# A change to a kernel

A Trainium2 kernel in raw Bass. Each change is traced through the code before it is run; then its result is given, and at the end why.

## The inputs

From the reference program:

~~~python
kernel_name = 'mk_adaln_d1_jaxref_r8_f70f1d'
~~~

The reference program's inputs, by name, type and shape:

~~~text
L0_attn_q: float32 [16, 256, 128]
L0_attn_Wq: float32 [128, 128]
L0_attn_bq: float32 [128]
L0_attn_Wk: float32 [128, 128]
L0_attn_bk: float32 [128]
L0_attn_Wv: float32 [128, 128]
L0_attn_bv: float32 [128]
L0_attn_Wo: float32 [128, 128]
L0_attn_bo: float32 [128]
L0_attn_rel_table: float32 [129, 8]
L0_ffn_rw1: float32 [128, 512]
L0_ffn_rb1: float32 [512]
L0_ffn_rw2: float32 [512, 8]
L0_ffn_rb2: float32 [8]
L0_ffn_w1: float32 [8, 128, 512]
L0_ffn_b1: float32 [8, 512]
L0_ffn_w2: float32 [8, 512, 128]
L0_ffn_b2: float32 [8, 128]
L0_c: float32 [16, 128]
L0_wmod: float32 [128, 768]
~~~

## The kernel

This version passes the check below. Parts that the changes do not touch are left out, as marked.

~~~python
import concourse.bass as bass
from concourse import mybir
from contextlib import ExitStack
B, S, E = 16, 256, 128
H, D = 16, 8
REL = 64
HID, EXP = 512, 8
EPS = 1e-5
TT = B * S // 128
JB = S // 128
FP = mybir.dt.float32
FR = mybir.dt.float32r
U32 = mybir.dt.uint32
ALU = mybir.AluOpType
ACT = mybir.ActivationFunctionType
AX = mybir.AxisListType
def rep(ap, axis, n):
    shape = list(ap.shape)
    shape.insert(axis, n)
    return ap.unsqueeze(axis).broadcast_to(shape)
HG = H // 4
PAIRS = H // 2
STEPS = B * PAIRS
AHEAD = 6
SLOTS = 8
STAGES = 4
RINGS = 4
RW = 3 * REL
PITCH = 320
BASES = (2 * REL - 1, 0)
COLS = (0, S - RW)
FIRST = slice(0, 4)
REST = slice(4, TT)
LAST = 4
LATE = B - 2
START = 7
M_SLOTS = ((("q23", 1),), (("logits", -3), ("v", 1)), (("k01", 1),), (("k23", 1),),
           (("y", -1), ("nh", 2)), (("u01", -2),), (("u23", -2),), (("q01", 2),))
X_SLOTS = ((), (), (("rows", -3),), (("turn", -2),), (("back", -2),), (), (("t", -1),), (("rank", -3),))
BY_ACT = ("y", "nh", "back")
M_OF, X_OF = {}, {}
M_DONE, X_DONE = {}, {}
# ... lines 43 to 58 left out
def so_far(done, b, p):
    n = PAIRS * b + p + 1
    at = n // PAIRS, n % PAIRS
    return done[at] if at in done else done["end"]
CT = 512
CHUNKS = B * S // CT
CK = CT // 128
EARLY = slice(0, 2 * CK)
LATER = slice(2 * CK, TT)
HK = HID // 128
TOKENS = B * S
ET = 384
EK = ET // 128
MOST = -(-TOKENS // ET)
AREA = TOKENS + ET
ROW = E + 1
JOBS = (2 * TOKENS + EXP * (ET - 1)) // ET
UNUSED = EXP * AREA
NO_ROW = 2 * TOKENS
def program(nc, q, Wq, bq, Wk, bk, Wv, bv, Wo, bo, rel, rw1, rb1, rw2, rb2, w1, b1, w2, b2, c,
            wmod, out):
    x_v = q.rearrange("b (n p) e -> p (b n) e", p=128)
    out_v = out.rearrange("b (n p) e -> p (b n) e", p=128)
    with ExitStack() as ctx:
        def sb(name, shape, dt=FP):
            return ctx.enter_context(nc.sbuf_tensor(name, shape, dt))
        X = sb("X", [128, TT, E])
        ident = sb("ident", [128, 128])
        modT = sb("modT", [128, 6, B])
        mv = sb("mv", [128, TT, 2])
        rstd = sb("rstd", [128, TT])
# ... lines 90 to 93 left out
        b1T = sb("b1T", [128, EXP, HK])
        b2T = sb("b2T", [128, EXP])
        rows = sb("rows", [128, 2, RINGS, 2, ROW])
        slot_u = sb("slot_u", [128, 2, TT], U32)
        earlier = sb("earlier", [128, TT + 1, EXP])
        ones = sb("ones", [128, 128])
        p2 = sb("p2", [128, TT])
        firstrow = sb("firstrow", [128, JOBS], U32)
        expert = sb("expert", [128, JOBS], U32)
        fill = sb("fill", [128, EK, ROW])
        slots_d = nc.dram_tensor("slots_d", (UNUSED + ET, ROW), FP, kind="Internal").ap()
        filled = ctx.enter_context(nc.semaphore("filled"))
        sent = [ctx.enter_context(nc.semaphore(f"sent{k}")) for k in range(RINGS)]
# ... lines 107 to 110 left out
                 (b1T[:], b1.rearrange("x (k p) -> p x k", p=128)),
                 (b2T[:], b2.rearrange("x p -> p x"))]
        pairs_d = nc.dram_tensor("pairs_d", (EXP, 2, 128, 2, HID), FP, kind="Internal").ap()
        attention(nc, x_v, X, ident, modT, mv, rstd, Wq, bq, Wk, bk, Wv, bv, Wo, bo, rel, c, wmod,
                  ahead, rw1_s, rb1T, rw2_s, rb2T, w1, w2, pairs_d, rows, slot_u, earlier, ones,
                  slots_d, sent, p2, firstrow, expert, fill, filled)
        mixture(nc, X, ident, modT, pairs_d, b1T, b2T, out_v, slots_d, sent, p2, firstrow, expert, filled)
def past(engine, semaphore, count):
    if not isinstance(count, int) or count > 0:
        engine.wait_ge(semaphore, count)
def shifted(b, p, n):
    return b + (p + n) // PAIRS, (p + n) % PAIRS
def before(b, p):
    return shifted(b, p, -1)
def shifted_hg(b, g):
    return b + g // HG, g % HG
def attention(nc, x_v, X, ident, modT, mv, rstd, Wq, bq, Wk, bk, Wv, bv, Wo, bo, rel, c, wmod,
              ahead, rw1_s, rb1T, rw2_s, rb2T, w1, w2, pairs_d, rows, slot_u, earlier, ones,
              slots_d, sent, p2, firstrow, expert, fill, filled):
    ctx = ExitStack()
    with ctx:
        def t(name, shape, dt=FP):
            return ctx.enter_context(nc.sbuf_tensor(name, shape, dt))
        dist_d = nc.dram_tensor("dist_d", (SLOTS, 2, 2, 128, PITCH), FP, kind="Internal").ap()
        dist_rows = dist_d.rearrange("s h q i c -> s i (h q) c")
        dist_flat = dist_d.rearrange("s h q i c -> s q h (i c)")
        Wqk_in = t("Wqk_in", [128, 2, E])
        Wqk = t("Wqk", [128, 2, H, 4, D])
        b_in = t("b_in", [1, 2, E])
        b_row = t("b_row", [1, 2, H, 4, D])
# ... lines 141 to 162 left out
        tmp = t("tmp", [128, TT])
        nrm = t("nrm", [128, 2, E])
        hT = t("hT", [128, S])
        xqk = t("xqk", [128, 4, 2, S])
        part = t("part", [128, 2, S], FR)
        Qst = t("Qst", [128, 2, HG, S], FR)
        Kst = t("Kst", [128, 2, HG, S], FR)
        V = t("V", [128, 2, JB, HG, 4, HG, D])
        stage = t("stage", [128, STAGES, 2, 2, RW])
        bias = t("bias", [128, SLOTS, 2, 2, S])
        NS = t("NS", [128, 2, 2, 2, S])
        nmax = t("nmax", [128, 2, 4])
        P = t("P", [128, 2, 2, 2, S])
        lsum = t("lsum", [128, 2, 2, 4, HG])
        linv = t("linv", [128, 2, 4, HG])
        linvD = t("linvD", [128, 2, 4, HG, D])
        PT = t("PT", [128, 2, 4, 2 * S])
        lrow = t("lrow", [128, S])
        zeros = t("zeros", [128, PITCH - RW])
        ctxT = t("ctxT", [128, S])
# ... lines 183 to 203 left out
        both = t("both", [128, 4, EXP])
# ... lines 205 to 207 left out
        v12 = t("v12", [128, 2, TT])
# ... lines 209 to 223 left out
        first_f = t("first_f", [128, JOBS])
        def pt(name, shape):
            return ctx.enter_context(nc.psum_tensor(name, shape, FP))
        psS = pt("psS", [128, 2, 512])
        psD = pt("psDist", [128, 2, 512])
        psT = pt("psT", [128, 2, 512])
        psO = pt("psO", [128, 512])
        psM = pt("psM", [128, 512])
        spare = psD[:, :, 2 * RW:2 * RW + 128]
        def sm(name):
            return ctx.enter_context(nc.semaphore(name))
        c_in, x_first, x_rest, wmod_in, qk_in, b_rows_in, weights_in, rel_in, ahead_in, cleared, pads_zero = (
            sm("c_in"), sm("x_first"), sm("x_rest"), sm("wmod_in"), sm("qk_in"), sm("b_rows_in"),
            sm("weights_in"), sm("rel_in"), sm("ahead_in"), sm("cleared"),
# ... lines 238 to 264 left out
        W_DMAS = 1 + 4 + 4 + 1
        def pad(engine, experts):
            engine.wait_ge(table, 1)
            for x in experts:
                n = engine.value_load(cnt_u[0:1, x:x + 1], min_val=0, max_val=TOKENS)
                engine.dma_start(slots_d[bass.ds(n + AREA * x, ET), :].rearrange("(p k) e -> p k e", p=128),
                                 fill[:]).then_inc(filled, 16)
        block = ctx.enter_context(nc.Block())
        @block.sync
        def _(sp):
            sp.dma_start(relB[:], rel[128:129, :]).then_inc(rel_in, 16)
            sp.dma_start(c_s[:], c).then_inc(c_in, 16)
            sp.dma_start(X[:, FIRST, :], x_v[:, FIRST, :]).then_inc(x_first, 16)
            for k, v in enumerate((bq, bk)):
                sp.dma_start(b_in[:, k, :], v.rearrange("(a e) -> a e", a=1)).then_inc(b_rows_in, 16)
# ... lines 280 to 291 left out
            def write(b, n):
                sp.wait_ge(dist_out, PAIRS * b + n + 1)
                past(sp, bias_in[n], 32 * b)
                sp.dma_start(dist_rows[n, :, :, 0:RW],
                             stage[:, n % STAGES, :, :, :].rearrange("p h q c -> p (h q) c")).then_inc(written[n], 16)
            def read(b, n):
                sp.wait_ge(written[n], 16 * b + 16)
                past(sp, max_done, 4 * (PAIRS * b + n) - 4 * SLOTS + 4)
                for q in range(2):
                    at = BASES[q]
                    src = dist_flat[n, q][:, at:at + 128 * (PITCH - 1)].rearrange("h (i c) -> i h c", c=PITCH - 1)
                    sp.dma_start(bias[:, n, :, q, COLS[q]:COLS[q] + RW], src[:, :, 0:RW]).then_inc(bias_in[n], 16)
            def load_piece(n):
                past(sp, pair_done, n)
                x, k = n // 2, n % 2
                src = w2[x].rearrange("(k p) e -> p k e", p=128) if k else w1[x].rearrange("p (k e) -> p k e", k=HK)
                sp.dma_start(raw[:].rearrange("p (k e) -> p k e", k=HK), src).then_inc(raw_in, 16)
            def store_piece(n):
                sp.wait_ge(pair_done, n + 1)
                sp.dma_start(pairs_d[n // 2, n % 2], pair[:].bitcast(FP)).then_inc(pair_out, 16)
# ... lines 312 to 345 left out
            def then(i):
                i.then_inc(pool_link, 1)
                links["n"] += 1
                pool.wait_ge(pool_link, links["n"])
# ... lines 350 to 358 left out
            def normalise(b):
                at = slice(2 * b, 2 * b + 2)
                then(pool.tensor_tensor(nrm[:], X[:, at, :], mv[:, at, 0:1].broadcast_to([128, 2, E]), ALU.subtract))
                pool.tensor_tensor(nrm[:], nrm[:], rep(rstd[:, at], 2, E), ALU.mult).then_inc(nrm_done, 1)
            def split_piece(n):
                pool.wait_ge(raw_in, 16 * n + 16)
                past(pool, pair_out, 16 * n)
                pool.tensor_tensor(pair[:, 0, :], raw[:], one[:], ALU.mult).then_inc(pair_high, 1)
                pool.wait_ge(pair_high, n + 1)
                pool.tensor_tensor(pair[:, 1, :], raw[:], pair[:, 0, :].bitcast(FP), ALU.subtract)\
                    .then_inc(pair_done, 1)
# ... lines 370 to 396 left out
            def widen(b):
                pool.wait_ge(linv_done, b + 1)
                past(pool, ctx_full, b)
                pool.tensor_copy(linvD[:].rearrange("p q a g d -> p (q a g) d"),
                                 rep(linv[:].rearrange("p q a g -> p (q a g)"), 2, D)).then_inc(linv_wide, 1)
# ... lines 402 to 413 left out
            def mix(r, half):
                pool.wait_ge(squashed, 2 * r + half + 1)
                at = slice(2 * half, 2 * half + 2)
                pool.tensor_tensor(th[:, at, :], z[:, at, :], th[:, at, :], ALU.mult).then_inc(mix_done, 1)
            def fill_rows(r):
                pool.wait_ge(x_act, so_far(X_DONE, r + 2, 4)[2])
                pool.tensor_copy(rows[:, 1, r % RINGS, :, 0:E], rows[:, 0, r % RINGS, :, 0:E])
                pool.tensor_copy(rows[:, :, r % RINGS, :, E:ROW].rearrange("p j k a -> p j (k a)"),
                                 token[:, :, 2 * r:2 * r + 2]).then_inc(moved, 1)
            def send(r):
                pool.wait_ge(slotted, r // 2 + 1)
                pool.wait_ge(moved, r + 1)
                for j in range(2):
                    for k in range(2):
                        n = 2 * r + k
                        pool.indirect_dma_start(
                            out=slots_d,
                            out_offset=bass.IndirectOffsetOnAxis(ap=slot_u[:, j, n:n + 1], axis=0),
                            in_=rows[:, j, r % RINGS, k, :], in_offset=None).then_inc(sent[r % RINGS], 16)
# ... lines 433 to 507 left out
            def gather(b, p):
                s = PAIRS * b + p
                for h in range(2):
                    act.wait_ge(turned, 2 * s + h + 1)
                    if p % 2 == 0 and h == 0:
                        past(act, values_done, HG * b + p // 2 - 1)
                    act.activation(PT[:, (p // 2) % 2, 2 * (p % 2) + h, :], psT[:, h, :], ACT.Copy)\
                        .then_inc(pt_done, 1)
# ... lines 516 to 523 left out
            def squash(r, half):
                act.wait_ge(m_dve, so_far(M_DONE, r + 2, 5 + half)[1])
                at = slice(2 * half, 2 * half + 2)
                act.activation(th[:, at, :], z[:, at, :], ACT.Tanh, scale=0.5).then_inc(squashed, 1)
            def sums(b):
                act.wait_ge(ctx_full, b + 1)
                past(act, ctx_done, b)
                act.activation(lrow[:], psO[:, S:2 * S], ACT.Copy).then_inc(lrow_done, 1)
            def back(r):
                past(act, sent[r % RINGS], 64 * (r // RINGS))
                act.activation(rows[:, 0, r % RINGS, :, 0:E], spare, ACT.Copy).then_inc(x_act, 1)
# ... lines 535 to 655 left out
            def spare_taken(b, p):
                past(pe, x_dve, X_DONE[b, p][1])
                past(pe, x_act, X_DONE[b, p][2])
# ... lines 659 to 708 left out
            def spread_l(b):
                pe.wait_ge(linv_wide, b + 1)
                for q in range(2):
                    mm = pe.transpose(psO[:, S + 128 * q:S + 128 * q + 128],
                                      linvD[:, q, :, :, :].rearrange("p a g d -> p (a g d)"), ident[:])
                mm.then_inc(ctx_full, 1)
# ... lines 715 to 759 left out
        def _(dve):
            linked = {"n": 0}
            def then(i):
                i.then_inc(link, 1)
                linked["n"] += 1
                dve.wait_ge(link, linked["n"])
# ... lines 766 to 833 left out
            def first(name, n, b, bank):
                dve.wait_ge(job_full, n + 1)
                take(name, b, bank).then_inc(job_done, 1)
# ... lines 837 to 853 left out
            def put_out(n, bank):
                p = n % PAIRS
                dve.wait_ge(dist_done, n + 1)
                if n >= STAGES:
                    dve.wait_ge(written[(n - STAGES) % SLOTS], 16 * ((n - STAGES) // SLOTS) + 16)
                dve.tensor_copy(stage[:, p % STAGES, :, :, :],
                                bank[:, :, 0:2 * RW].rearrange("p h (q c) -> p h q c", q=2)).then_inc(dist_out, 1)
            def moments(first, last):
                for n in range(first, last):
                    i = dve.bn_stats(stats[:, n, :], X[:, n, :])
                return i
# ... lines 865 to 905 left out
            def inverses(b):
                dve.wait_ge(exp_done, 4 * PAIRS * (b + 1))
                past(dve, linv_wide, b)
                dve.reciprocal(linv[:], lsum[:, b % 2, :, :, :]).then_inc(linv_done, 1)
            def context(b):
                dve.wait_ge(lrow_done, b + 1)
                if b > 0:
                    dve.wait_ge(m_full, so_far(M_DONE, b, 4)[0])
                dve.tensor_tensor(ctxT[:], psO[:, 0:S], lrow[:], ALU.mult).then_inc(ctx_done, 1)
            def halve():
                dve.wait_ge(ahead_in, 16 * len(ahead))
                dve.tensor_scalar(rw2_s[:], rw2_s[:], 0.5, None, ALU.mult).then_inc(halved, 1)
                dve.wait_ge(consts_done, 1)
                dve.tensor_scalar(least[:], until[:], 0.0, 1.2e-38, ALU.is_le, ALU.mult)
                dve.memset(places[:, 0:1], 0.0)
                then(dve.memset(places[:, 1:2], 1.0))
            def mix(r, half):
                dve.wait_ge(squashed, 2 * r + half + 1)
                at = slice(2 * half, 2 * half + 2)
                dve.tensor_tensor(th[:, at, :], z[:, at, :], th[:, at, :], ALU.mult).then_inc(mix_late, 1)
# ... lines 926 to 946 left out
            def moments_again(r):
                dve.wait_ge(x_dve, so_far(X_DONE, r + 1, 6)[1])
                past(dve, norm2_done, r)
                for k in range(2):
                    i = dve.bn_stats(stats2[:, k, :], X[:, 2 * r + k, :])
                i.then_inc(measured, 1)
            def variance(r):
                dve.wait_ge(measured, 2 * r + 1)
                for k in range(2):
                    i = dve.bn_aggr(mv2[:, k, :], stats2[:, k, :])
                i.then_inc(measured, 1)
            def slots(m, n):
                if n == 0:
                    dve.wait_ge(x_dve, so_far(X_DONE, 2 * m + 4, 7)[1])
                    dve.tensor_reduce(slot_f[:], slot_c[:], AX.X, ALU.add).then_inc(slot_link, 1)
                else:
                    dve.wait_ge(slot_link, m + 1)
                    dve.tensor_copy(slot_u[:, :, 4 * m:4 * m + 4], slot_f[:]).then_inc(slotted, 1)
# ... lines 965 to 977 left out
                def link_up(n):
                    if chosen_m is not None and 3 <= p <= 5:
                        choose(chosen_m, 3 * (p - 3) + n)
                    elif slotted_m is not None and p == 0 and n < 2:
                        slots(slotted_m, n)
# ... lines 983 to 1039 left out
            dve.tensor_scalar(ex[:], ex[:], float(EXP - 1), None, ALU.min)
            then(dve.tensor_scalar(first_f[:], first_f[:], float(UNUSED), None, ALU.min))
            dve.tensor_copy(expert[:], ex[:])
            dve.tensor_copy(firstrow[:], first_f[:])
            then(dve.tensor_tensor(vals[:], chosen[:], rep(logit[:], 1, 2), ALU.mult))
            then(dve.tensor_reduce(v12[:], vals[:], AX.X, ALU.add))
            dve.tensor_tensor(p2[:], v12[:, 1, :], v12[:, 0, :], ALU.subtract)
def statistics(then, dve, X, mv, stats, tiles):
    for n in range(tiles.start, tiles.stop):
        i = dve.bn_stats(stats[:, n, :], X[:, n, :])
    then(i)
    for n in range(tiles.start, tiles.stop):
        i = dve.bn_aggr(mv[:, n, :], stats[:, n, :])
    then(i)
def inverse(then, dve, rstd, mv, tmp, tiles):
    then(dve.reciprocal(rstd[:, tiles], rstd[:, tiles]))
    newton(then, dve, rstd[:, tiles], mv[:, tiles, 1], tmp[:, tiles])
def newton(then, dve, r, v, tmp):
    then(dve.tensor_tensor(tmp, r, r, ALU.mult))
    then(dve.tensor_tensor(tmp, tmp, v, ALU.mult))
    then(dve.tensor_scalar(tmp, tmp, -0.5, 1.5, ALU.mult, ALU.add))
    then(dve.tensor_tensor(r, r, tmp, ALU.mult))
def mixture(nc, X, ident, modT, pairs_d, b1T, b2T, out_v, slots_d, sent, p2, firstrow, expert, filled):
    with ExitStack() as ctx:
        def t(name, shape, dt=FP):
            return ctx.enter_context(nc.sbuf_tensor(name, shape, dt))
        def sm(name):
            return ctx.enter_context(nc.semaphore(name))
        results_d = nc.dram_tensor("results_d", (2 * TOKENS, E), FP, kind="Internal").ap()
        p1 = t("p1", [128, TT])
        y = t("y", [128, 2, EK, E])
        row_u = t("row_u", [128, JOBS, EK], U32)
        y_sent = [sm("y_sent0"), sm("y_sent1")]
        experts(nc, ident, slots_d, results_d, pairs_d, b1T, b2T, firstrow, expert, y, row_u, sent,
                filled, y_sent)
        combine(nc, X, ident, modT, results_d, p1, p2, y_sent, out_v)
def experts(nc, ident, slots_d, results_d, pairs_d, b1T, b2T, firstrow, expert, y, row_u, sent,
            filled, y_sent):
    with ExitStack() as ctx:
        def t(name, shape, dt=FP):
            return ctx.enter_context(nc.sbuf_tensor(name, shape, dt))
        def pt(name, shape):
            return ctx.enter_context(nc.psum_tensor(name, shape, FP))
        def sm(name):
            return ctx.enter_context(nc.semaphore(name))
        x = t("x", [128, 2, EK, ROW])
        wUp = t("wUp", [128, 2, 2, HID], FR)
        wDown = t("wDown", [128, 2, 2, HID], FR)
        xH = t("xH", [128, 2, ET], FR)
        xL = t("xL", [128, 2, ET], FR)
        F = t("F", [128, HK, ET])
        FH = t("FH", [128, 2, HK, ET], FR)
        FL = t("FL", [128, 2, HK, ET], FR)
        yT = t("yT2", [128, 2, ET])
        psX = pt("psX", [128, 512])
        psH = pt("psH", [128, 2, 512])
        psD = pt("psD", [128, 2, 512])
        psY = pt("psY", [128, 2, 512])
        x_in = [sm("x_in0"), sm("x_in1")]
        up_in = [sm("up_in0"), sm("up_in1")]
        down_in = [sm("down_in0"), sm("down_in1")]
        x_turned, x_high, x_low, rows_known = sm("x_turned"), sm("x_high"), sm("x_low"), sm("rows_known")
        up, silu, high, low, down, y_biased, y_turned, y_rows = (
            sm("up"), sm("silu"), sm("high"), sm("low"), sm("down"), sm("y_biased"), sm("y_turned"),
            sm("y_rows"))
        block = ctx.enter_context(nc.Block())
        def of_tile(engine, j):
            return engine.value_load(expert[0:1, j:j + 1], min_val=0, max_val=EXP - 1)
        def arrivals(j):
            return 16 * (j // 2) + 16
        @block.sync
        def _(sp):
            def load_x(j):
                past(sp, x_turned, j - 1)
                past(sp, rows_known, j - 1)
                n = sp.value_load(firstrow[0:1, j:j + 1], min_val=0, max_val=UNUSED)
                sp.dma_start(x[:, j % 2, :, :], slots_d[bass.ds(n, ET), :].rearrange(
                    "(p k) e -> p k e", p=128)).then_inc(x_in[j % 2], 16)
            def load_w(j, n, w, used, count, arrived):
                e = of_tile(sp, j)
                past(sp, used, count)
                sp.dma_start(w[:, j % 2, :, :].bitcast(FP), pairs_d[bass.ds(e, 1), n].rearrange("a p s h -> p (a s) h"))\
                    .then_inc(arrived[j % 2], 16)
            for k in range(RINGS):
                sp.wait_ge(sent[k], 16 * 4 * B // RINGS)
            sp.wait_ge(filled, 16 * (EXP + 1))
            load_x(0)
            load_w(0, 0, wUp, up, 0, up_in)
            load_x(1)
            load_w(0, 1, wDown, down, 0, down_in)
            for n, w, arrived in ((0, wUp, up_in), (1, wDown, down_in)):
                load_w(1, n, w, up, 0, arrived)
            for j in range(2, JOBS + 2):
                if j < JOBS:
                    load_x(j)
                if 2 <= j - 1 < JOBS:
                    load_w(j - 1, 0, wUp, up, HK * (j - 2), up_in)
                if 2 <= j - 2 < JOBS:
                    load_w(j - 2, 1, wDown, down, j - 3, down_in)
        @block.gpsimd
        def _(pool):
            def send(j):
                pool.wait_ge(y_rows, j + 1)
                for k in range(EK):
                    pool.indirect_dma_start(
                        out=results_d,
                        out_offset=bass.IndirectOffsetOnAxis(ap=row_u[:, j, k:k + 1], axis=0),
                        in_=y[:, j % 2, k, :], in_offset=None, bounds_check=2 * TOKENS - 1,
                        oob_is_err=False).then_inc(y_sent[j % 2], 16)
            for j in range(JOBS):
                send(j)
        @block.scalar
        def _(act):
            def split_x(j):
                act.wait_ge(x_turned, j + 1)
                past(act, up, HK * (j - 1))
                act.activation(xH[:, j % 2, :], psX[:, 0:ET], ACT.Copy).then_inc(x_high, 1)
            def rows(j):
                act.wait_ge(y_turned, j + 1)
                past(act, y_sent[j % 2], 16 * EK * (j // 2))
                act.activation(y[:, j % 2, :, :], psY[:, j % 2, 0:ET].rearrange("p (k e) -> p k e", k=EK),
                               ACT.Copy).then_inc(y_rows, 1)
            def unit(j, k, e):
                act.wait_ge(up, HK * j + k + 1)
                past(act, low, HK * (j - 1) + k + 1)
                act.activation(F[:, k, :], psH[:, k % 2, 0:ET], ACT.Silu,
                               bias=b1T[:, bass.ds(e, 1), k:k + 1].rearrange("p a k -> p (a k)"))\
                    .then_inc(silu, 1)
            def split_f(j, k):
                act.wait_ge(silu, HK * j + k + 1)
                if k == 0:
                    past(act, down, j - 1)
                act.activation(FH[:, j % 2, k, :], F[:, k, :], ACT.Copy).then_inc(high, 1)
            split_x(0)
            for j in range(JOBS + 2):
                if j < JOBS:
                    e = of_tile(act, j)
                    for k in range(HK):
                        unit(j, k, e)
                        if k == 1 and j + 1 < JOBS:
                            split_x(j + 1)
                        if k > 0:
                            split_f(j, k - 1)
                    split_f(j, HK - 1)
                if j >= 2:
                    rows(j - 2)
        @block.tensor
        def _(pe):
            def turn_x(j):
                pe.wait_ge(x_in[j % 2], arrivals(j))
                past(pe, x_high, j)
                past(pe, x_low, j)
                for k in range(EK):
                    mm = pe.transpose(psX[:, 128 * k:128 * k + 128], x[:, j % 2, k, 0:E], ident[:])
                mm.then_inc(x_turned, 1)
            def turn_y(j):
                pe.wait_ge(y_biased, j + 1)
                past(pe, y_rows, j - 1)
                for i in range(EK):
                    at = slice(128 * i, 128 * i + 128)
                    mm = pe.transpose(psY[:, j % 2, at], yT[:, j % 2, at], ident[:])
                mm.then_inc(y_turned, 1)
            def go_up(j, k):
                if k == 0:
                    pe.wait_ge(up_in[j % 2], arrivals(j))
                    pe.wait_ge(x_low, j + 1)
                past(pe, silu, HK * j + k - 1)
                par, at = j % 2, slice(128 * k, 128 * k + 128)
                out = psH[:, k % 2, 0:ET]
                pe.matmul(out, wUp[:, par, 0, at], xH[:, par, :], start=True, stop=False)
                pe.matmul(out, wUp[:, par, 0, at], xL[:, par, :], start=False, stop=False)
                pe.matmul(out, wUp[:, par, 1, at], xH[:, par, :], start=False, stop=True).then_inc(up, 1)
            def go_down(j):
                pe.wait_ge(down_in[j % 2], arrivals(j))
                pe.wait_ge(low, HK * j + HK)
                past(pe, y_biased, j - 1)
                par = j % 2
                out = psD[:, par, 0:ET]
                for k in range(HK):
                    at = slice(128 * k, 128 * k + 128)
                    pe.matmul(out, wDown[:, par, 0, at], FH[:, par, k, :], start=(k == 0), stop=False)
                    pe.matmul(out, wDown[:, par, 0, at], FL[:, par, k, :], start=False, stop=False)
                    mm = pe.matmul(out, wDown[:, par, 1, at], FH[:, par, k, :], start=False, stop=(k == HK - 1))
                mm.then_inc(down, 1)
            turn_x(0)
            for j in range(JOBS + 2):
                if j < JOBS:
                    for k in range(HK):
                        go_up(j, k)
                        if k == 1 and j + 1 < JOBS:
                            turn_x(j + 1)
                if j >= 2:
                    turn_y(j - 2)
                if 0 <= j - 1 < JOBS:
                    go_down(j - 1)
        @block.vector
        def _(dve):
            def split_x(j):
                dve.wait_ge(x_high, j + 1)
                past(dve, up, HK * (j - 1))
                dve.tensor_copy(row_u[:, j, :], x[:, j % 2, :, E:ROW].rearrange("p k a -> p (k a)"))\
                    .then_inc(rows_known, 1)
                dve.tensor_tensor(xL[:, j % 2, :], psX[:, 0:ET], xH[:, j % 2, :].bitcast(FP), ALU.subtract)\
                    .then_inc(x_low, 1)
            def split_f(j, k):
                dve.wait_ge(high, HK * j + k + 1)
                if k == 0:
                    past(dve, down, j - 1)
                dve.tensor_tensor(FL[:, j % 2, k, :], F[:, k, :], FH[:, j % 2, k, :].bitcast(FP), ALU.subtract)\
                    .then_inc(low, 1)
            def add_bias(j):
                e = of_tile(dve, j)
                dve.wait_ge(down, j + 1)
                past(dve, y_turned, j - 1)
                dve.tensor_scalar(yT[:, j % 2, :], psD[:, j % 2, 0:ET], b2T[:, bass.ds(e, 1)], None,
                                  ALU.add).then_inc(y_biased, 1)
            split_x(0)
            for j in range(JOBS + 2):
                if j >= 2:
                    add_bias(j - 2)
                if j < JOBS:
                    for k in range(HK):
                        if k == 1 and j + 1 < JOBS:
                            split_x(j + 1)
                        split_f(j, k)
def combine(nc, X, ident, modT, results_d, p1, p2, y_sent, out_v):
    with ExitStack() as ctx:
        def t(name, shape, dt=FP):
            return ctx.enter_context(nc.sbuf_tensor(name, shape, dt))
        def sm(name):
            return ctx.enter_context(nc.semaphore(name))
        y1 = t("y1", [128, TT, E])
        y2 = t("y2", [128, TT, E])
        gbR = t("gbR", [B, E])
        gbB = t("gbB", [128, B, E])
        psG = ctx.enter_context(nc.psum_tensor("psG", [128, 2, 512], FP))
        psL = ctx.enter_context(nc.psum_tensor("psL", [128, 512], FP))
        loaded = [sm(f"loaded{c}") for c in range(CHUNKS)]
        probs, weighted, summed, gated, added, stored = (
            sm("probs"), sm("weighted"), sm("summed"), sm("gated"), sm("added"), sm("stored"))
        gates_turned, gates_out, gate_rows, gates_wide = (
            sm("gates_turned"), sm("gates_out"), sm("gate_rows"), sm("gates_wide"))
        block = ctx.enter_context(nc.Block())
        @block.sync
        def _(sp):
            for par in range(2):
                sp.wait_ge(y_sent[par], 16 * EK * ((JOBS + 1 - par) // 2))
            for c in range(CHUNKS):
                at = slice(CK * c, CK * c + CK)
                for j, y in enumerate((y1, y2)):
                    src = results_d[TOKENS * j:TOKENS * j + TOKENS, :].rearrange("(n p) e -> p n e", p=128)
                    sp.dma_start(y[:, at, :], src[:, at, :]).then_inc(loaded[c], 16)
            for c in range(CHUNKS):
                at = slice(CK * c, CK * c + CK)
                sp.wait_ge(added, c + 1)
                sp.dma_start(out_v[:, at, :], y2[:, at, :]).then_inc(stored, 16)
            sp.wait_ge(stored, 16 * CHUNKS)
        @block.scalar
        def _(act):
            act.activation(p2[:], p2[:], ACT.Exp).then_inc(probs, 1)
            act.wait_ge(gates_turned, 1)
            act.activation(gbR[:], psL[0:B, 0:E], ACT.Copy).then_inc(gates_out, 1)
            for g in range(B * E // 512):
                act.wait_ge(gate_rows, g + 1)
                act.activation(gbB[:, 4 * g:4 * g + 4, :].rearrange("p b e -> p (b e)"),
                               psG[:, g % 2, :], ACT.Copy).then_inc(gates_wide, 1)
            act.wait_ge(probs, 4)
            for c in range(CHUNKS):
                act.wait_ge(loaded[c], 32)
                for k in range(CK):
                    n = CK * c + k
                    i = act.activation(y1[:, n, :], y1[:, n, :], ACT.Copy, scale=p1[:, n:n + 1])
                i.then_inc(weighted, 1)
        @block.tensor
        def _(pe):
            pe.transpose(psL[0:B, 0:E], modT[:, 5, :], ident[:]).then_inc(gates_turned, 1)
            pe.wait_ge(gates_out, 1)
            for g in range(B * E // 512):
                past(pe, gates_wide, g - 1)
                for k in range(4):
                    b = 4 * g + k
                    mm = pe.matmul(psG[:, g % 2, 128 * k:128 * k + 128],
                                   ident[0:B, b:b + 1].broadcast_to([B, 128]), gbR[:],
                                   start=True, stop=True)
                mm.then_inc(gate_rows, 1)
        @block.vector
        def _(dve):
            dve.wait_ge(probs, 1)
            dve.tensor_scalar(p1[:], p2[:], 1.0, None, ALU.add).then_inc(probs, 1)
            dve.wait_ge(probs, 2)
            dve.reciprocal(p1[:], p1[:]).then_inc(probs, 1)
            dve.wait_ge(probs, 3)
            dve.tensor_tensor(p2[:], p2[:], p1[:], ALU.mult).then_inc(probs, 1)
            dve.wait_ge(probs, 4)
            for c in range(CHUNKS):
                at = slice(CK * c, CK * c + CK)
                dve.wait_ge(weighted, c + 1)
                for k in range(CK):
                    n = CK * c + k
                    i = dve.scalar_tensor_tensor(out=y2[:, n, :], in0=y2[:, n, :], scalar=p2[:, n:n + 1],
                                                 in1=y1[:, n, :], op0=ALU.mult, op1=ALU.add)
                i.then_inc(summed, 1)
                dve.wait_ge(summed, c + 1)
                dve.wait_ge(gates_wide, c // 2 + 1)
                yb = y2[:, at, :].rearrange("p (b k) e -> p b k e", b=2)
                dve.tensor_tensor(yb, yb, rep(gbB[:, 2 * c:2 * c + 2, :], 2, 2), ALU.mult)\
                    .then_inc(gated, 1)
        @block.gpsimd
        def _(pool):
            for c in range(CHUNKS):
                at = slice(CK * c, CK * c + CK)
                pool.wait_ge(gated, c + 1)
                pool.tensor_tensor(y2[:, at, :], y2[:, at, :], X[:, at, :], ALU.add).then_inc(added, 1)
_INS = ['L0_attn_q', 'L0_attn_Wq', 'L0_attn_bq', 'L0_attn_Wk', 'L0_attn_bk', 'L0_attn_Wv',
        'L0_attn_bv', 'L0_attn_Wo', 'L0_attn_bo', 'L0_attn_rel_table', 'L0_ffn_rw1', 'L0_ffn_rb1',
        'L0_ffn_rw2', 'L0_ffn_rb2', 'L0_ffn_w1', 'L0_ffn_b1', 'L0_ffn_w2', 'L0_ffn_b2', 'L0_c',
        'L0_wmod']
_OUTS = [((16, 256, 128), 'float32')]
def kernel(**inputs):
# ... lines 1359 to 1364 left out
    for name in _INS:
        a = _np.ascontiguousarray(inputs[name])
        arrays[f"in_{name}_dram"] = a
        args.append(nc.dram_tensor(f"in_{name}_dram", a.shape, _mybir.dt.from_np(a.dtype), kind="ExternalInput").ap())
    for i, (shape, dtype) in enumerate(_OUTS):
        dt = _mybir.dt.from_np(_np.dtype(dtype))
        args.append(nc.dram_tensor(f"out_{i}_dram", shape, dt, kind="ExternalOutput").ap())
# ... lines 1372 to 1375 left out
~~~

## The check

Each version is built for the chip and then run in the instruction-level simulator with its race detector on. The run must end, and the outputs must be finite and agree with the reference within bounds. A version can fail by a data race, a semaphore race, a deadlock, NaN or inf, wrong values, a read of memory that it has not written, or a refusal by the build. The simulator fills memory that was never written with NaN and refuses most reads of bytes that still belong to an earlier tile.

## Change 1, to the kernel above

~~~diff
--- before.py
+++ after.py
@@ -111,10 +111,15 @@
                  (b1T[:], b1.rearrange("x (k p) -> p x k", p=128)),
                  (b2T[:], b2.rearrange("x p -> p x"))]
         pairs_d = nc.dram_tensor("pairs_d", (EXP, 2, 128, 2, HID), FP, kind="Internal").ap()
-        attention(nc, x_v, X, ident, modT, mv, rstd, Wq, bq, Wk, bk, Wv, bv, Wo, bo, rel, c, wmod,
+        block = ctx.enter_context(nc.Block())
+        def sm(name):
+            return ctx.enter_context(nc.semaphore(name))
+        planned = sm("planned")
+        attention(nc, block, sm, planned, x_v, X, ident, modT, mv, rstd, Wq, bq, Wk, bk, Wv, bv, Wo, bo, rel, c, wmod,
                   ahead, rw1_s, rb1T, rw2_s, rb2T, w1, w2, pairs_d, rows, slot_u, earlier, ones,
                   slots_d, sent, p2, firstrow, expert, fill, filled)
-        mixture(nc, X, ident, modT, pairs_d, b1T, b2T, out_v, slots_d, sent, p2, firstrow, expert, filled)
+        mixture(nc, block, sm, planned, X, ident, modT, pairs_d, b1T, b2T, out_v, slots_d, sent, p2, firstrow,
+                expert, filled)
 def past(engine, semaphore, count):
     if not isinstance(count, int) or count > 0:
         engine.wait_ge(semaphore, count)
@@ -124,7 +129,7 @@
     return shifted(b, p, -1)
 def shifted_hg(b, g):
     return b + g // HG, g % HG
-def attention(nc, x_v, X, ident, modT, mv, rstd, Wq, bq, Wk, bk, Wv, bv, Wo, bo, rel, c, wmod,
+def attention(nc, block, sm, planned, x_v, X, ident, modT, mv, rstd, Wq, bq, Wk, bk, Wv, bv, Wo, bo, rel, c, wmod,
               ahead, rw1_s, rb1T, rw2_s, rb2T, w1, w2, pairs_d, rows, slot_u, earlier, ones,
               slots_d, sent, p2, firstrow, expert, fill, filled):
     ctx = ExitStack()
@@ -134,6 +139,16 @@
         dist_d = nc.dram_tensor("dist_d", (SLOTS, 2, 2, 128, PITCH), FP, kind="Internal").ap()
         dist_rows = dist_d.rearrange("s h q i c -> s i (h q) c")
         dist_flat = dist_d.rearrange("s h q i c -> s q h (i c)")
+        bias = t("bias", [128, SLOTS, 2, 2, S])
+        PT = t("PT", [128, 2, 4, 2 * S])
+        P = t("P", [128, 2, 2, 2, S])
+        NS = t("NS", [128, 2, 2, 2, S])
+        Qst = t("Qst", [128, 2, HG, S], FR)
+        Kst = t("Kst", [128, 2, HG, S], FR)
+        xqk = t("xqk", [128, 4, 2, S])
+        stage = t("stage", [128, STAGES, 2, 2, RW])
+        V = t("V", [128, 2, JB, HG, 4, HG, D])
+        part = t("part", [128, 2, S], FR)
         Wqk_in = t("Wqk_in", [128, 2, E])
         Wqk = t("Wqk", [128, 2, H, 4, D])
         b_in = t("b_in", [1, 2, E])
@@ -163,20 +178,10 @@
         tmp = t("tmp", [128, TT])
         nrm = t("nrm", [128, 2, E])
         hT = t("hT", [128, S])
-        xqk = t("xqk", [128, 4, 2, S])
-        part = t("part", [128, 2, S], FR)
-        Qst = t("Qst", [128, 2, HG, S], FR)
-        Kst = t("Kst", [128, 2, HG, S], FR)
-        V = t("V", [128, 2, JB, HG, 4, HG, D])
-        stage = t("stage", [128, STAGES, 2, 2, RW])
-        bias = t("bias", [128, SLOTS, 2, 2, S])
-        NS = t("NS", [128, 2, 2, 2, S])
         nmax = t("nmax", [128, 2, 4])
-        P = t("P", [128, 2, 2, 2, S])
         lsum = t("lsum", [128, 2, 2, 4, HG])
         linv = t("linv", [128, 2, 4, HG])
         linvD = t("linvD", [128, 2, 4, HG, D])
-        PT = t("PT", [128, 2, 4, 2 * S])
         lrow = t("lrow", [128, S])
         zeros = t("zeros", [128, PITCH - RW])
         ctxT = t("ctxT", [128, S])
@@ -230,8 +235,6 @@
         psO = pt("psO", [128, 512])
         psM = pt("psM", [128, 512])
         spare = psD[:, :, 2 * RW:2 * RW + 128]
-        def sm(name):
-            return ctx.enter_context(nc.semaphore(name))
         c_in, x_first, x_rest, wmod_in, qk_in, b_rows_in, weights_in, rel_in, ahead_in, cleared, pads_zero = (
             sm("c_in"), sm("x_first"), sm("x_rest"), sm("wmod_in"), sm("qk_in"), sm("b_rows_in"),
             sm("weights_in"), sm("rel_in"), sm("ahead_in"), sm("cleared"),
@@ -269,7 +272,6 @@
                 n = engine.value_load(cnt_u[0:1, x:x + 1], min_val=0, max_val=TOKENS)
                 engine.dma_start(slots_d[bass.ds(n + AREA * x, ET), :].rearrange("(p k) e -> p k e", p=128),
                                  fill[:]).then_inc(filled, 16)
-        block = ctx.enter_context(nc.Block())
         @block.sync
         def _(sp):
             sp.dma_start(relB[:], rel[128:129, :]).then_inc(rel_in, 16)
@@ -1040,10 +1042,10 @@
             dve.tensor_scalar(ex[:], ex[:], float(EXP - 1), None, ALU.min)
             then(dve.tensor_scalar(first_f[:], first_f[:], float(UNUSED), None, ALU.min))
             dve.tensor_copy(expert[:], ex[:])
-            dve.tensor_copy(firstrow[:], first_f[:])
+            dve.tensor_copy(firstrow[:], first_f[:]).then_inc(planned, 1)
             then(dve.tensor_tensor(vals[:], chosen[:], rep(logit[:], 1, 2), ALU.mult))
             then(dve.tensor_reduce(v12[:], vals[:], AX.X, ALU.add))
-            dve.tensor_tensor(p2[:], v12[:, 1, :], v12[:, 0, :], ALU.subtract)
+            dve.tensor_tensor(p2[:], v12[:, 1, :], v12[:, 0, :], ALU.subtract).then_inc(planned, 1)
 def statistics(then, dve, X, mv, stats, tiles):
     for n in range(tiles.start, tiles.stop):
         i = dve.bn_stats(stats[:, n, :], X[:, n, :])
@@ -1059,29 +1061,25 @@
     then(dve.tensor_tensor(tmp, tmp, v, ALU.mult))
     then(dve.tensor_scalar(tmp, tmp, -0.5, 1.5, ALU.mult, ALU.add))
     then(dve.tensor_tensor(r, r, tmp, ALU.mult))
-def mixture(nc, X, ident, modT, pairs_d, b1T, b2T, out_v, slots_d, sent, p2, firstrow, expert, filled):
-    with ExitStack() as ctx:
-        def t(name, shape, dt=FP):
-            return ctx.enter_context(nc.sbuf_tensor(name, shape, dt))
-        def sm(name):
-            return ctx.enter_context(nc.semaphore(name))
-        results_d = nc.dram_tensor("results_d", (2 * TOKENS, E), FP, kind="Internal").ap()
-        p1 = t("p1", [128, TT])
-        y = t("y", [128, 2, EK, E])
-        row_u = t("row_u", [128, JOBS, EK], U32)
-        y_sent = [sm("y_sent0"), sm("y_sent1")]
-        experts(nc, ident, slots_d, results_d, pairs_d, b1T, b2T, firstrow, expert, y, row_u, sent,
-                filled, y_sent)
-        combine(nc, X, ident, modT, results_d, p1, p2, y_sent, out_v)
-def experts(nc, ident, slots_d, results_d, pairs_d, b1T, b2T, firstrow, expert, y, row_u, sent,
-            filled, y_sent):
+def mixture(nc, block, sm, planned, X, ident, modT, pairs_d, b1T, b2T, out_v, slots_d, sent, p2, firstrow,
+            expert, filled):
     with ExitStack() as ctx:
         def t(name, shape, dt=FP):
             return ctx.enter_context(nc.sbuf_tensor(name, shape, dt))
         def pt(name, shape):
             return ctx.enter_context(nc.psum_tensor(name, shape, FP))
-        def sm(name):
-            return ctx.enter_context(nc.semaphore(name))
+        results_d = nc.dram_tensor("results_d", (2 * TOKENS, E), FP, kind="Internal").ap()
+        p1 = t("p1", [128, TT])
+        y = t("y", [128, 2, EK, E])
+        row_u = t("row_u", [128, JOBS, EK], U32)
+        y1 = t("y1", [128, TT, E])
+        y2 = t("y2", [128, TT, E])
+        gbR = t("gbR", [B, E])
+        y_sent = [sm("y_sent0"), sm("y_sent1")]
+        loaded = [sm(f"loaded{c}") for c in range(CHUNKS)]
+        probs, weighted, summed, gated, added, stored = (
+            sm("probs"), sm("weighted"), sm("summed"), sm("gated"), sm("added"), sm("stored"))
+        gates_turned, gates_out, gates_wide = sm("gates_turned"), sm("gates_out"), sm("gates_wide")
         x = t("x", [128, 2, EK, ROW])
         wUp = t("wUp", [128, 2, 2, HID], FR)
         wDown = t("wDown", [128, 2, 2, HID], FR)
@@ -1095,6 +1093,7 @@
         psH = pt("psH", [128, 2, 512])
         psD = pt("psD", [128, 2, 512])
         psY = pt("psY", [128, 2, 512])
+        psL = pt("psL", [128, 512])
         x_in = [sm("x_in0"), sm("x_in1")]
         up_in = [sm("up_in0"), sm("up_in1")]
         down_in = [sm("down_in0"), sm("down_in1")]
@@ -1102,11 +1101,13 @@
         up, silu, high, low, down, y_biased, y_turned, y_rows = (
             sm("up"), sm("silu"), sm("high"), sm("low"), sm("down"), sm("y_biased"), sm("y_turned"),
             sm("y_rows"))
-        block = ctx.enter_context(nc.Block())
         def of_tile(engine, j):
             return engine.value_load(expert[0:1, j:j + 1], min_val=0, max_val=EXP - 1)
         def arrivals(j):
             return 16 * (j // 2) + 16
+        def gate(b, n):
+            at = slice(128 * (b % 4), 128 * (b % 4) + 128 * n)
+            return (psH, psD)[b // 8][:, b % 8 // 4, at].rearrange("p (b e) -> p b e", b=n)
         @block.sync
         def _(sp):
             def load_x(j):
@@ -1120,13 +1121,14 @@
                 past(sp, used, count)
                 sp.dma_start(w[:, j % 2, :, :].bitcast(FP), pairs_d[bass.ds(e, 1), n].rearrange("a p s h -> p (a s) h"))\
                     .then_inc(arrived[j % 2], 16)
+            sp.wait_ge(planned, 1)
+            load_w(0, 0, wUp, up, 0, up_in)
+            load_w(0, 1, wDown, down, 0, down_in)
             for k in range(RINGS):
                 sp.wait_ge(sent[k], 16 * 4 * B // RINGS)
             sp.wait_ge(filled, 16 * (EXP + 1))
             load_x(0)
-            load_w(0, 0, wUp, up, 0, up_in)
             load_x(1)
-            load_w(0, 1, wDown, down, 0, down_in)
             for n, w, arrived in ((0, wUp, up_in), (1, wDown, down_in)):
                 load_w(1, n, w, up, 0, arrived)
             for j in range(2, JOBS + 2):
@@ -1136,6 +1138,18 @@
                     load_w(j - 1, 0, wUp, up, HK * (j - 2), up_in)
                 if 2 <= j - 2 < JOBS:
                     load_w(j - 2, 1, wDown, down, j - 3, down_in)
+            for par in range(2):
+                sp.wait_ge(y_sent[par], 16 * EK * ((JOBS + 1 - par) // 2))
+            for c in range(CHUNKS):
+                at = slice(CK * c, CK * c + CK)
+                for j, dst in enumerate((y1, y2)):
+                    src = results_d[TOKENS * j:TOKENS * j + TOKENS, :].rearrange("(n p) e -> p n e", p=128)
+                    sp.dma_start(dst[:, at, :], src[:, at, :]).then_inc(loaded[c], 16)
+            for c in range(CHUNKS):
+                at = slice(CK * c, CK * c + CK)
+                sp.wait_ge(added, c + 1)
+                sp.dma_start(out_v[:, at, :], y2[:, at, :]).then_inc(stored, 16)
+            sp.wait_ge(stored, 16 * CHUNKS)
         @block.gpsimd
         def _(pool):
             def send(j):
@@ -1148,6 +1162,10 @@
                         oob_is_err=False).then_inc(y_sent[j % 2], 16)
             for j in range(JOBS):
                 send(j)
+            for c in range(CHUNKS):
+                at = slice(CK * c, CK * c + CK)
+                pool.wait_ge(gated, c + 1)
+                pool.tensor_tensor(y2[:, at, :], y2[:, at, :], X[:, at, :], ALU.add).then_inc(added, 1)
         @block.scalar
         def _(act):
             def split_x(j):
@@ -1170,6 +1188,20 @@
                 if k == 0:
                     past(act, down, j - 1)
                 act.activation(FH[:, j % 2, k, :], F[:, k, :], ACT.Copy).then_inc(high, 1)
+            def weighted_part(c):
+                act.wait_ge(loaded[c], 32)
+                if c == 0:
+                    act.wait_ge(x_low, JOBS)
+                past(act, summed, c - 1)
+                for k in range(CK):
+                    n = CK * c + k
+                    i = act.activation((psX, psL)[c % 2][:, E * k:E * k + E], y1[:, n, :], ACT.Copy,
+                                       scale=p1[:, n:n + 1])
+                i.then_inc(weighted, 1)
+            act.wait_ge(planned, 2)
+            act.activation(p2[:], p2[:], ACT.Exp).then_inc(probs, 1)
+            act.wait_ge(gates_turned, 1)
+            act.activation(gbR[:], psL[0:B, 0:E], ACT.Copy).then_inc(gates_out, 1)
             split_x(0)
             for j in range(JOBS + 2):
                 if j < JOBS:
@@ -1183,6 +1215,10 @@
                     split_f(j, HK - 1)
                 if j >= 2:
                     rows(j - 2)
+            act.wait_ge(probs, 4)
+            act.wait_ge(gates_out, 1)
+            for c in range(CHUNKS):
+                weighted_part(c)
         @block.tensor
         def _(pe):
             def turn_x(j):
@@ -1221,6 +1257,8 @@
                     pe.matmul(out, wDown[:, par, 0, at], FL[:, par, k, :], start=False, stop=False)
                     mm = pe.matmul(out, wDown[:, par, 1, at], FH[:, par, k, :], start=False, stop=(k == HK - 1))
                 mm.then_inc(down, 1)
+            pe.wait_ge(planned, 2)
+            pe.transpose(psL[0:B, 0:E], modT[:, 5, :], ident[:]).then_inc(gates_turned, 1)
             turn_x(0)
             for j in range(JOBS + 2):
                 if j < JOBS:
@@ -1232,6 +1270,14 @@
                     turn_y(j - 2)
                 if 0 <= j - 1 < JOBS:
                     go_down(j - 1)
+            pe.wait_ge(gates_out, 1)
+            pe.wait_ge(silu, HK * JOBS)
+            pe.wait_ge(y_biased, JOBS)
+            for b in range(B):
+                mm = pe.matmul(gate(b, 1)[:, 0, :], ident[0:B, b:b + 1].broadcast_to([B, 128]), gbR[:],
+                               start=True, stop=True)
+                if b % 4 == 3:
+                    mm.then_inc(gates_wide, 1)
         @block.vector
         def _(dve):
             def split_x(j):
@@ -1253,6 +1299,12 @@
                 past(dve, y_turned, j - 1)
                 dve.tensor_scalar(yT[:, j % 2, :], psD[:, j % 2, 0:ET], b2T[:, bass.ds(e, 1)], None,
                                   ALU.add).then_inc(y_biased, 1)
+            dve.wait_ge(probs, 1)
+            dve.tensor_scalar(p1[:], p2[:], 1.0, None, ALU.add).then_inc(probs, 1)
+            dve.wait_ge(probs, 2)
+            dve.reciprocal(p1[:], p1[:]).then_inc(probs, 1)
+            dve.wait_ge(probs, 3)
+            dve.tensor_tensor(p2[:], p2[:], p1[:], ALU.mult).then_inc(probs, 1)
             split_x(0)
             for j in range(JOBS + 2):
                 if j >= 2:
@@ -1262,74 +1314,6 @@
                         if k == 1 and j + 1 < JOBS:
                             split_x(j + 1)
                         split_f(j, k)
-def combine(nc, X, ident, modT, results_d, p1, p2, y_sent, out_v):
-    with ExitStack() as ctx:
-        def t(name, shape, dt=FP):
-            return ctx.enter_context(nc.sbuf_tensor(name, shape, dt))
-        def sm(name):
-            return ctx.enter_context(nc.semaphore(name))
-        y1 = t("y1", [128, TT, E])
-        y2 = t("y2", [128, TT, E])
-        gbR = t("gbR", [B, E])
-        gbB = t("gbB", [128, B, E])
-        psG = ctx.enter_context(nc.psum_tensor("psG", [128, 2, 512], FP))
-        psL = ctx.enter_context(nc.psum_tensor("psL", [128, 512], FP))
-        loaded = [sm(f"loaded{c}") for c in range(CHUNKS)]
-        probs, weighted, summed, gated, added, stored = (
-            sm("probs"), sm("weighted"), sm("summed"), sm("gated"), sm("added"), sm("stored"))
-        gates_turned, gates_out, gate_rows, gates_wide = (
-            sm("gates_turned"), sm("gates_out"), sm("gate_rows"), sm("gates_wide"))
-        block = ctx.enter_context(nc.Block())
-        @block.sync
-        def _(sp):
-            for par in range(2):
-                sp.wait_ge(y_sent[par], 16 * EK * ((JOBS + 1 - par) // 2))
-            for c in range(CHUNKS):
-                at = slice(CK * c, CK * c + CK)
-                for j, y in enumerate((y1, y2)):
-                    src = results_d[TOKENS * j:TOKENS * j + TOKENS, :].rearrange("(n p) e -> p n e", p=128)
-                    sp.dma_start(y[:, at, :], src[:, at, :]).then_inc(loaded[c], 16)
-            for c in range(CHUNKS):
-                at = slice(CK * c, CK * c + CK)
-                sp.wait_ge(added, c + 1)
-                sp.dma_start(out_v[:, at, :], y2[:, at, :]).then_inc(stored, 16)
-            sp.wait_ge(stored, 16 * CHUNKS)
-        @block.scalar
-        def _(act):
-            act.activation(p2[:], p2[:], ACT.Exp).then_inc(probs, 1)
-            act.wait_ge(gates_turned, 1)
-            act.activation(gbR[:], psL[0:B, 0:E], ACT.Copy).then_inc(gates_out, 1)
-            for g in range(B * E // 512):
-                act.wait_ge(gate_rows, g + 1)
-                act.activation(gbB[:, 4 * g:4 * g + 4, :].rearrange("p b e -> p (b e)"),
-                               psG[:, g % 2, :], ACT.Copy).then_inc(gates_wide, 1)
-            act.wait_ge(probs, 4)
-            for c in range(CHUNKS):
-                act.wait_ge(loaded[c], 32)
-                for k in range(CK):
-                    n = CK * c + k
-                    i = act.activation(y1[:, n, :], y1[:, n, :], ACT.Copy, scale=p1[:, n:n + 1])
-                i.then_inc(weighted, 1)
-        @block.tensor
-        def _(pe):
-            pe.transpose(psL[0:B, 0:E], modT[:, 5, :], ident[:]).then_inc(gates_turned, 1)
-            pe.wait_ge(gates_out, 1)
-            for g in range(B * E // 512):
-                past(pe, gates_wide, g - 1)
-                for k in range(4):
-                    b = 4 * g + k
-                    mm = pe.matmul(psG[:, g % 2, 128 * k:128 * k + 128],
-                                   ident[0:B, b:b + 1].broadcast_to([B, 128]), gbR[:],
-                                   start=True, stop=True)
-                mm.then_inc(gate_rows, 1)
-        @block.vector
-        def _(dve):
-            dve.wait_ge(probs, 1)
-            dve.tensor_scalar(p1[:], p2[:], 1.0, None, ALU.add).then_inc(probs, 1)
-            dve.wait_ge(probs, 2)
-            dve.reciprocal(p1[:], p1[:]).then_inc(probs, 1)
-            dve.wait_ge(probs, 3)
-            dve.tensor_tensor(p2[:], p2[:], p1[:], ALU.mult).then_inc(probs, 1)
             dve.wait_ge(probs, 4)
             for c in range(CHUNKS):
                 at = slice(CK * c, CK * c + CK)
@@ -1337,19 +1321,13 @@
                 for k in range(CK):
                     n = CK * c + k
                     i = dve.scalar_tensor_tensor(out=y2[:, n, :], in0=y2[:, n, :], scalar=p2[:, n:n + 1],
-                                                 in1=y1[:, n, :], op0=ALU.mult, op1=ALU.add)
+                                                 in1=(psX, psL)[c % 2][:, E * k:E * k + E], op0=ALU.mult,
+                                                 op1=ALU.add)
                 i.then_inc(summed, 1)
                 dve.wait_ge(summed, c + 1)
                 dve.wait_ge(gates_wide, c // 2 + 1)
                 yb = y2[:, at, :].rearrange("p (b k) e -> p b k e", b=2)
-                dve.tensor_tensor(yb, yb, rep(gbB[:, 2 * c:2 * c + 2, :], 2, 2), ALU.mult)\
-                    .then_inc(gated, 1)
-        @block.gpsimd
-        def _(pool):
-            for c in range(CHUNKS):
-                at = slice(CK * c, CK * c + CK)
-                pool.wait_ge(gated, c + 1)
-                pool.tensor_tensor(y2[:, at, :], y2[:, at, :], X[:, at, :], ALU.add).then_inc(added, 1)
+                dve.tensor_tensor(yb, yb, rep(gate(2 * c, 2), 2, 2), ALU.mult).then_inc(gated, 1)
 _INS = ['L0_attn_q', 'L0_attn_Wq', 'L0_attn_bq', 'L0_attn_Wk', 'L0_attn_bk', 'L0_attn_Wv',
         'L0_attn_bv', 'L0_attn_Wo', 'L0_attn_bo', 'L0_attn_rel_table', 'L0_ffn_rw1', 'L0_ffn_rb1',
         'L0_ffn_rw2', 'L0_ffn_rb2', 'L0_ffn_w1', 'L0_ffn_b1', 'L0_ffn_w2', 'L0_ffn_b2', 'L0_c',
~~~

### Trace

1. The diff, in order.
- `program`: one `nc.Block()`, one `sm`, and a new semaphore `planned`, all passed to `attention` and `mixture`.
- `attention`: ten large tensors move to the front of its SBUF stack (`bias`, `PT`, `P`, `NS`, `Qst`, `Kst`, `xqk`, `stage`, `V`, `part`). Its own `sm` and block go.
- DVE tail: `planned` is incremented on the `firstrow` copy and on the `p2` subtract.
- `mixture` absorbs `experts` and `combine`. `psL` joins the PSUM set; `gbB`, `psG` and `gate_rows` go.
- SP: weights of tile 0 are loaded before the `sent` waits; final loads and stores are appended.
- Pool: adds appended. ACT: `Exp`, `gbR`, and `weighted_part` into `psX`/`psL`. PE: gate transpose first, gate matmuls last into `psH`/`psD`. DVE: `p1`/`p2` work first, combine last with PSUM operands.

2. The removed blocks were the barriers between phases. Mixture bytes now overlie attention bytes with only semaphores between. Attention offsets per partition, from the common base: `bias` 0-32768, `PT` -49152, `P` -57344, `NS` -65536, `Qst` -73728, `Kst` -81920, `xqk` -90112, `stage` -102400, `V` -110592, `part` -112640. Mixture, with JOBS = 11256 // 384 = 29: `p1` 0-128, `y` -3200, `row_u` -3548 (3552 if rounded to 32), `y1` -19936, `y2` -36320, `gbR` -36832, `x` -39928, `wUp` about 39936-48128, `wDown` -56320, `xH` -59392, `xL` -62464, `F` -68608, `FH` -80896, `FL` -93184, `yT` -96256. So mixture overlies only `bias` to the first half of `stage`. The small tensors used late (`cnt_u`, `vals`, `v12`, `first_f`, `token`) lie above 112640 and are untouched.

3. Could the first weight DMA hit live `PT` or `P`? SP does `sp.wait_ge(planned, 1)`. The increment sits at the end of the DVE stream, behind `context(15)`, which waits `lrow_done` 16, from ACT's `sums`, which waits `ctx_full` 16, from PE's `spread_l(15)`. `context` multiplies the finished `psO[:, 0:S]`, so the PE products reading `PT` must precede it; the transposes reading `P` precede `gather`, which writes `PT`. PE completes matmuls in program order by the Trainium skill's TensorE page. These two overlays are ordered.

4. `p1` and `y` over `bias`: each bias DMA is consumed under `max_done` before the last softmax, upstream of step 3's chain. `xH`, `xL`, `F` over `NS`, and `F`, `FH` over `Qst`/`Kst`, belong to the same finished chain. `FL` and `yT` over `stage`: `read` waits `written[n]` at 16b + 16, so the DMA out of `stage` has landed before the bias arrives and the last maxima run. `maxima`, `exps`, `scores` are left out; the printed counts give this order.

5. PSUM. Attention: `psS` banks 0-1, `psDist` 2-3, `psT` 4-5, `psO` 6, `psM` 7. Mixture: `psX` 0, `psH` 1-2, `psD` 3-4, `psY` 5-6, `psL` 7. PE's early transpose into bank 7 waits `planned` 2; the `psM` products y, nh, u and logits feed the routing that ends in `p2`, and DVE reads the count product in `psM[:, 0:EXP]` earlier in its stream than the `p2` subtract, so their readers have finished. The last `spare` reader on ACT is `back`; PE's bank 2 write waits `x_low`, behind ACT's `split_x`, later in ACT's strict FIFO. `turn_x(0)` waits the SP load, which needs `sent` from rows that `back` filled. No conflict here.

6. `expert` is written one instruction before the `firstrow` copy that carries the increment. DVE is strict FIFO and the increment fires on completion, so SP sees both. ACT's `of_tile` is behind `planned` 2. DVE's own `value_load` of `expert` comes after `dve.wait_ge(probs, 1)`, fed by ACT after `planned` 2, so the register read is semaphore-ordered too. The `p2` subtract is read by ACT only at `planned` 2.

7. DRAM: the early `load_w(0, ...)` reads `pairs_d`. `store_piece` writes it on the same queue, and the DMA page says one queue does not order a reader after a writer. Pool's `past(pool, pair_out, 16 * n)` covers stores 0 to 14 at n = 15; the wait for the sixteenth would be in SP's lines 312 to 345, left out. The `sent` and `filled` waits formerly in between concern `slots_d`. Whether the former block end mattered remains unseen.

8. `slots_d`: `load_x(0)` still follows all four `sent` waits at 256 and `filled` at 144. `load_w(1, ...)` keeps its place. `x_in`, `up_in`, `down_in` see the same order per parity, and tile 0's wUp and wDown halves are separate from tile 1's.

9. `probs`: ACT 1, DVE 2, 3, 4, each gated by the previous value. ACT waits 4 before `weighted_part`; DVE needs only ACT's early Exp. ACT waits `gates_turned`, PE needs only `planned` 2. No cycle: DVE reaches `split_x(0)` after `probs` 3, ACT after the `gbR` copy, PE after its transpose.

10. `weighted_part`: CK = 4, so 512 fp32, one whole bank. c = 0 writes `psX` after `x_low` 29, DVE's last read of it; ACT's own reads and PE's writes precede that. c = 1 writes `psL`, last read by ACT under `gates_out`. c = 2 waits `summed` 1, so chunk 0's reads of `psX` ended; c = 7 waits `summed` 6, chunk 5 on `psL`. DVE's chunk c waits `weighted` c + 1. The two engines stay on opposite banks.

11. Gate matmuls: PE waits `silu` 116 (ACT's last read of `psH`) and `y_biased` 29 (DVE's last of `psD`). b = 0 goes to `psH` bank 0 columns 0-127, b = 7 to bank 1 columns 384-511, b = 15 to `psD` bank 1. `gates_wide` rises at b = 3, 7, 11, 15. DVE chunk 0 needs 1, chunk 3 needs 2 and reads b = 6, 7 at columns 256-511, chunk 7 needs 4. PE has left a bank before DVE reads it. Repeated `start=True` clears bits only, and nothing accumulates, so earlier columns keep data.

12. Legality: `scalar_tensor_tensor` has one PSUM tensor (`in1`), `y2` and the scalar in SBUF. The gating `tensor_tensor` has one PSUM input, shape [128, 2, 2, 128] matching `yb`. Both meet the one-PSUM-input rule. ACT writes fp32 to PSUM. Pool touches SBUF only.

13. End counts: `y_sent` waits 16 * 3 * 15 and 16 * 3 * 14 for 15 even and 14 odd tiles, a match. `y1`/`y2` share no bytes with `x`, `y`, `F`. ACT's `loaded[c]` 32 carries both loads to DVE through `weighted`. Pool waits `gated`, SP waits `added`; `stored` reaches 128.

14. Semaphores are not reused between phases, so no stale value can satisfy a wait. The total cannot be formed, but visible sets are below the 256 on the core, of which some are reserved. They are entered after the block and so leave before it; the Trainium skill does not say how the builder treats that.

15. Weighing: each replaced barrier has a printed semaphore chain. The riskiest new access is the early `load_w(0, ...)` into `wUp`/`wDown` over `PT` and `P`, closed by `sp.wait_ge(planned, 1)`. The remaining doubts are the unseen last `pair_out` wait and the block's handling. The forecast is a pass.

Verdict before the run: it passes the check (chance of passing: 79 in 100).

### Result

The version passed the check. It also gave the right result on a Trainium2 chip.

## Why change 1 passed

A near version failed with a data race:

~~~text
PsumBankConflict: PSUM bank conflict (core 0): DVE READ(psH) and the earlier PE WRITE(psH) both use PSUM bank 1, partitions 0-31, and nothing orders them: the earlier instruction is PE instruction #4030 and engine DVE is only synchronized with PE instructions through #4028.
Prior Instruction I-16543 :  PE Matmult out=[dt.float32@psH_set+384:[[1024, 128], [1, 128]]] in=[dt.float32@gbR_set:[[128, 16], [1, 128]], dt.float32@ident_set+3:[[128, 16], [0, 128]]] start_tensor_calc=True stop_tensor_calc=True tile_size=(32, 128) tile_position=(0, 0)  update:S[gates_wide]++1
[cut]
~~~

From that version to this one:

~~~diff
--- before.py
+++ after.py
@@ -1277,5 +1277,5 @@
                 mm = pe.matmul(gate(b, 1)[:, 0, :], ident[0:B, b:b + 1].broadcast_to([B, 128]), gbR[:],
                                start=True, stop=True)
-                if b % 2:
+                if b % 4 == 3:
                     mm.then_inc(gates_wide, 1)
         @block.vector
@@ -1326,5 +1326,5 @@
                 i.then_inc(summed, 1)
                 dve.wait_ge(summed, c + 1)
-                dve.wait_ge(gates_wide, c + 1)
+                dve.wait_ge(gates_wide, c // 2 + 1)
                 yb = y2[:, at, :].rearrange("p (b k) e -> p b k e", b=2)
                 dve.tensor_tensor(yb, yb, rep(gate(2 * c, 2), 2, 2), ALU.mult).then_inc(gated, 1)
~~~

The easiest place to break is the DVE's direct read of gate rows in PSUM, in banks that PE writes. `gate(b, 1)` puts four batches of 128 columns in each bank. `if b % 4 == 3: mm.then_inc(gates_wide, 1)` raises the semaphore only after a bank's fourth matmul, and `dve.wait_ge(gates_wide, c // 2 + 1)` makes chunks 0 and 1 wait for b = 3, chunks 2 and 3 for b = 7, and chunks 6 and 7 for b = 15. PE has then left the bank that DVE reads.

The near version incremented under `if b % 2:` and waited for `c + 1`. Chunk 0's wait proved only the writes through b = 1, when its own columns 0 to 255 were ready, while nothing ordered its read after b = 2 and b = 3, which write columns 256 to 511 of the same bank. The message shows this: the write at `psH_set+384` with `ident_set+3` is b = 3, PE instruction #4030, while DVE is synchronized only through #4028, which the count makes b = 1.

The deciding rule is in the message and in the Trainium skill's PSUM page: two engines on one bank and 32-partition quadrant need ordering, even at disjoint columns.

Elsewhere, `sp.wait_ge(planned, 1)` holds the early weight loads off `PT` and `P`.

The trace in hindsight. Step 11 decided the riskiest part: it traced increments at b = 3, 7, 11, 15 and concluded that PE leaves a bank before DVE reads it. The step 2 offsets, 29 jobs, `silu` 116 and the `y_sent` counts recompute correctly. No wait or count in the trace proved false, but step 15 overstates when it says that each replaced barrier has a printed semaphore chain. Step 7 had left one wait unseen, and step 4 gives no order for `xqk`, at bytes 81920 to 90112, which `FL` at 80896 to 93184 covers whole.

Steps 3 to 5 rest partly on left-out lines (`maxima`, `exps`, `scores`, and the place where `context` is called). Step 7 left the last `pair_out` wait open and step 14 left open how the builder treats semaphores that leave before the block. The pass settles both for the build and the simulator; the right result on the chip agrees, without proving the unseen wait. Step 15 named the early `load_w(0, ...)` as riskiest, while the near run failed at the gate bank that step 11 had already closed.

To carry over. When a consumer starts reading PSUM directly instead of an SBUF copy, check that its wait covers the producer's writes to the whole bank and quadrant, not only to the columns being read, except those later writes that themselves wait for the consumer's read.
